# A change to a kernel

A Trainium2 kernel in raw Bass. Each change is traced through the code before it is run; then its result is given, and at the end why.

## The inputs

From the reference program:

~~~python
kernel_name = 'mk_decoder_preln_d1_seqx_r8_6d1da4'
~~~

The reference program's inputs, by name, type and shape:

~~~text
x: float32 [4, 512, 128]
ctx_1024: float32 [4, 77, 128]
mask_BxS2_ik0: int32 [4, 77]
L0_attn_Wq: float32 [128, 128]
L0_attn_bq: float32 [128]
L0_attn_Wk: float32 [128, 128]
L0_attn_bk: float32 [128]
L0_attn_Wv: float32 [128, 128]
L0_attn_bv: float32 [128]
L0_attn_Wo: float32 [128, 128]
L0_attn_bo: float32 [128]
L0_xattn_Wq: float32 [128, 128]
L0_xattn_bq: float32 [128]
L0_xattn_Wk: float32 [128, 128]
L0_xattn_bk: float32 [128]
L0_xattn_Wv: float32 [128, 128]
L0_xattn_bv: float32 [128]
L0_ffn_gate_weight: float32 [8, 128]
L0_ffn_w_gate: float32 [8, 64, 128]
L0_ffn_w_up: float32 [8, 64, 128]
L0_ffn_w_down: float32 [8, 128, 64]
L0_ffn_ws_gate: float32 [128, 128]
L0_ffn_ws_up: float32 [128, 128]
L0_ffn_ws_down: float32 [128, 128]
~~~

## The kernel

This version passes the check below. Parts that the changes do not touch are left out, as marked.

~~~python
from contextlib import ExitStack
import concourse.bass as bass
from concourse import mybir
ALU = mybir.AluOpType
ACT = mybir.ActivationFunctionType
AX_X = mybir.AxisListType.X
F32 = mybir.dt.float32
BF16 = mybir.dt.bfloat16
I32 = mybir.dt.int32
U32 = mybir.dt.uint32
P = 128
B = 4
N = 512
NT = N // P
H = 16
DK = P // H
NK = 77
E = 8
# ... lines 19 to 25 left out
EPS = 1e-5
ROUTE = 2.5
FAR = -1e30
MAX_TILES = [(qt, g, k) for qt, k in enumerate((4, 2, 1, 1)) for g in range(0, 4, k)]
NM = len(MAX_TILES)
XMAX_TILES = [(qt, h, n) for qt in range(NT) for h, n in ((0, 6), (6, 5), (11, 5))]
PIECES = ([[(g, 0, 0)] for g in range(4)]
# ... lines 33 to 35 left out
GROUPS = [(half, e) for half in range(2) for e in range(2)]
NG = len(GROUPS)
SLOTS = 3 * NG
STEPS = 4
HEAD = SLOTS // 3
TPG = len(PIECES)
TILES = TPG * NG
# ... lines 43 to 49 left out
def on_pool(t):
    return t % TPG not in ON_DVE
def applied_before(t, pool):
    return sum(on_pool(x) == pool for x in range(t))
# ... lines 54 to 57 left out
def set_tiles(s):
    return range(TPG * (s // 3) + SETS[s % 3][0], TPG * (s // 3) + SETS[s % 3][1])
def kind_of(t):
    return 0 if t % TPG < 4 else 1 if t % TPG < 8 else 2
def s_tiles(i, j):
    tiles = set_tiles(i)
    return tiles[j:j + 1] if i % 3 < 2 else tiles if j == 0 else ()
def maxima(i, j):
    if 5 <= i < 8:
        return GROUP_3.get((i, j), ())
    if i % 3 < 2:
        n = AHEAD + 5 * (i % 3) + j
        return tuple(range(n, min(n + 1 + (i % 3 == 0 and j == 3), NM)))
    return (j,)
def max_group(s, i):
    grp = i // 3 + 1 + (i % 3 == 2)
    return s + grp // NG, grp % NG
def max_stage(i, s):
    return not (s == B - 1 and i >= SLOTS - 4)
def run_slots(slot):
    for s in range(B):
        for i in range(SLOTS):
            slot(i, s=s, c=s - 1 if s else None, e=s - 2 if s > 1 and i < HEAD else None)
    for i in range(SLOTS):
        slot(i, c=B - 1, e=B - 2 if i < HEAD else None)
    for i in range(HEAD):
        slot(i, e=B - 1)
class Ring:
    def __init__(self, banks, ready, free):
        self.banks, self.ready, self.free, self.uses = banks, ready, free, {}
# ... lines 88 to 92 left out
    def freed(self, key):
        return self.free[self.uses[key] % len(self.banks)]
    def written(self, key):
        return self.uses[key] + 1
    def emptied(self, key):
        return self.uses[key] // len(self.banks) + 1
def decoder_layer(nc, x, ctx_in, mask, w, bias_cols, bias_rows, wgu, wd, gate, squares, decay, sel, iota,
# ... lines 100 to 103 left out
    with ctx:
        def sb(name, shape, dt=F32):
            return ctx.enter_context(nc.sbuf_tensor(name, shape, dt))
# ... lines 107 to 111 left out
        mask_scr = nc.dram_tensor("mask_scr", (NPART, B * NK), BF16, kind="Internal").ap()
        kx_scr = nc.dram_tensor("kx_scr", (NPART, P, B * NK), BF16, kind="Internal").ap()
# ... lines 114 to 116 left out
        bo2 = sb("bo2", [P, P])
        wgu_sb = sb("wgu_sb", [P, 2, FC * P])
        wd_sb = sb("wd_sb", [P, FC, P])
        gate_sb = sb("gate_sb", [P, E])
        id_f = sb("id_f", [P, P])
        id_b = sb("id_b", [P, P], BF16)
        diag_b = sb("diag_b", [P, 4, P], BF16)
# ... lines 124 to 130 stand in the diff
        mask_b = sb("mask_b", [B, NPART, NK], BF16)
        xin = [sb(f"xin{i}", [P, NT, P]) for i in range(2)]
# ... lines 133 to 139 stand in the diff
        xnT = sb("xnT", [P, N])
        qk_r = sb("qk_r", [P, 2, N])
        q_part = sb("q_part", [P, NPART, N], BF16)
        k_part = sb("k_part", [P, NPART, N], BF16)
        Qs = sb("Qs", [P, H, N], BF16)
        Ks = sb("Ks", [P, H, N], BF16)
        Vs = [sb(f"Vs{i}", [P, NT, H, 32]) for i in range(2)]
        mx = sb("mx", [P, NT, 4])
        mx_r = sb("mx_r", [P, NT, 4])
        mx_part = sb("mx_part", [P, NT, P // 4, 4], BF16)
        mxT = sb("mxT", [NPART * 4, N], BF16)
        Ps = sb("Ps", [P, TPG, N])
        Nh = sb("Nh", [P, 2, N])
        den = sb("den", [P, NT * 4, 2])
        at = sb("at", [P, NT, P])
        atT = sb("atT", [P, N])
        x1 = sb("x1", [P, NT, P])
        Kx_all = sb("Kx_all", [P, H * B * NK + P], BF16)
        Kx = Kx_all[:, 0:H * B * NK].rearrange("p (h t) -> p h t", h=H)
# ... lines 159 to 165 stand in the diff
        qx_part = sb("qx_part", [P, NPART, N], BF16)
        Qx = sb("Qx", [P, H, N], BF16)
        mxx = sb("mxx", [P, NT, H])
        mxx_r = sb("mxx_r", [P, NT, H])
        mxx_part = sb("mxx_part", [P, NT, P // H, H], BF16)
        mxxT = sb("mxxT", [NPART * H, N], BF16)
        Px = sb("Px", [P, 8, N])
        cin = Px[0:NK, 0, :].rearrange("p (b d) -> p b d", d=P)
        cT = Px[:, 1, 0:B * NK]
        kx_r = Px[:, 2, 0:B * NK]
        kx_part = Px[:, 3, 0:NPART * B * NK // 2].bitcast(BF16).rearrange("p (i t) -> p i t", i=NPART)
# ... lines 177 to 183 left out
        x2 = sb("x2", [P, NT, P])
# ... lines 185 to 193 left out
        comb_f = sb("comb_f", [P, NT, E])
        comb_r = sb("comb_r", [P, NT, E])
        comb_part = sb("comb_part", [P, NT, P // E, E], BF16)
# ... lines 197 to 202 left out
        yo = x2
        bank = [ctx.enter_context(nc.psum_tensor(f"bank{i}", [P, N], F32)) for i in range(8)]
# ... lines 205 to 234 left out
        s_ln = sem("s_ln")
        s_rstd = sem("s_rstd")
# ... lines 237 to 240 left out
        mx_split = sem("mx_split")
        exp_done = sem("exp_done")
        dec_pool = sem("dec_pool")
# ... lines 244 to 246 left out
        m_ready, m_free = sem("m_ready"), [sem("m_free0"), sem("m_free1")]
        sc_ready, sc_free = sem("sc_ready"), [sem("sc_free0"), sem("sc_free1")]
        sa_ready, sa_free = sem("sa_ready"), [sem("sa_free0")]
        x_ln = sem("x_ln")
        x_rstd = sem("x_rstd")
# ... lines 252 to 254 left out
        xmx_split = sem("xmx_split")
        xpv_done = sem("xpv_done")
        x_norm = sem("x_norm")
        g_step = sem("g_step")
# ... lines 259 to 261 left out
        sc = Ring(bank[0:2], sc_ready, sc_free)
        m = Ring(bank[2:4], m_ready, m_free)
        sa = Ring(bank[4:5], sa_ready, sa_free)
        cb = Ring(bank[5:7], c_ready, c_free)
# ... lines 266 to 268 left out
        def _(pe):
# ... lines 270 to 275 left out
            def turn(ps, src):
                for t in range(NT):
                    last = pe.transpose(ps[:, P * t:P * t + P], src(t), id_f[:, :])
                return last
            def s_front(b):
                pe.wait_ge(s_xn, b + 1)
                ps = use(m, ("xnT", b))
                turn(ps, lambda t: xn[:, t, :]).then_inc(m_ready, 1)
            def s_project(b):
                pe.wait_ge(m.freed(("xnT", b)), m.emptied(("xnT", b)))
                for name, i in (("q", WQ), ("k", WK)):
                    ps = use(m, (name, b))
                    mm(ps[:, :], w_sb[:, i, :], xnT[:, :]).then_inc(m_ready, 1)
            def s_values_in(b):
# ... lines 290 to 292 left out
                last.then_inc(m_ready, 1)
            def s_max(b, grp, n):
                half, e = GROUPS[grp]
                qt, g0, k = MAX_TILES[n]
                wd_ = P * (qt + 1)
                if n == 0 and b == 0 and half == 0:
                    pe.wait_ge(group_in[grp], 128)
                elif n == 0:
                    pe.wait_ge(stack_in[half], 128 * (b + half))
                ps = use(m, ("max", b, grp, n))
# ... lines 303 to 308 left out
                ins.then_inc(m_ready, 1)
            def s_max_turn(b, grp):
                pe.wait_ge(mx_split, 4 * (NG * b + grp) + 4)
                ps = use(m, ("turn", b, grp))
                for t in range(NT):
                    ins = pe.transpose(ps[:, P // 2 * t:P // 2 * (t + 1)].bitcast(BF16),
                                       mx_part[:, t].rearrange("p i h -> p (i h)"), id_b[:, :])
                ins.then_inc(m_ready, 1)
            def s_scores(b, t):
                half, e = GROUPS[t // TPG]
                if t % TPG == 0:
                    pe.wait_ge(max_row, 16 * (NG * b + t // TPG + 1))
                ps = use(sc, (b, t))
                for g, kt, c in PIECES[t % TPG]:
# ... lines 323 to 325 left out
            def s_values(b, s):
                half, e = GROUPS[s // 3]
                if s % 6 == 0:
                    pe.wait_ge(m.freed(("v", b)), m.emptied(("v", b)))
                    use(sa, (b, half))
                ps = sa.bank((b, half))
                done = TILES * b + TPG * (s // 3) + SETS[s % 3][1]
                pe.wait_ge(dec_pool, applied_before(done, True))
                pe.wait_ge(dec_dve, applied_before(done, False))
                pieces = [(i, *piece) for i in range(*SETS[s % 3]) for piece in PIECES[i]]
                for i, g, kt, c in sorted(pieces, key=lambda p: (p[2], p[1])):
                    h = head(half, e, g)
                    last = mm(ps[32 * g:32 * g + 32, P * kt:N], Vs[b % 2][:, kt, h, :], Ps[:, i, c:c + N - P * kt],
                              start=(e == 0 and kt == 0), stop=(e == 1 and kt == 2))
                last.then_inc(pv_done, 1)
            def s_tail(b, half):
                pe.wait_ge(sa_free[0], sa.emptied((b, half)))
                ps = use(cb, ("tail", b, half))
                turn(ps, lambda t: Nh[:, half, P * t:P * t + P]).then_inc(c_ready, 1)
            def s_at(b):
                pe.wait_ge(cb.freed(("tail", b, 1)), cb.emptied(("tail", b, 1)))
                ps = use(cb, ("at", b))
                turn(ps, lambda t: at[:, t, :]).then_inc(c_ready, 1)
            def s_out_proj(b):
                pe.wait_ge(cb.freed(("at", b)), cb.emptied(("at", b)))
# ... lines 351 to 359 left out
            def context():
                pe.wait_ge(ctx_in_s, 16)
                ps = use(cb, "ctx")
                for b in range(B):
                    last = pe.transpose(ps[:, NK * b:NK * b + NK], cin[:, b, :], id_f[0:NK, 0:NK])
                last.then_inc(c_ready, 1)
            def context_keys():
                pe.wait_ge(cb.freed("ctx"), cb.emptied("ctx"))
                ps = use(cb, "kx")
                mm(ps[:, 0:B * NK], w_sb[:, WXK, :], cT[:, :]).then_inc(c_ready, 1)
            def context_values():
                ps = use(cb, "vx")
                for b in range(B):
                    last = mm(ps[0:NK, P * b:P * b + P], cT[:, NK * b:NK * b + NK], w_sb[:, WXV, :])
                last.then_inc(c_ready, 1)
            def c_norm(b):
                pe.wait_ge(x_xn, 2 * b + 1)
                ps = use(cb, ("xn2T", b))
                turn(ps, lambda t: xn2[:, t, :]).then_inc(c_ready, 1)
            def c_queries(b):
                pe.wait_ge(cb.freed(("xn2T", b)), cb.emptied(("xn2T", b)))
                ps = use(cb, ("xq", b))
                mm(ps[:, :], w_sb[:, WXQ, :], xn2T[:, :]).then_inc(c_ready, 1)
            def c_max(b, n):
# ... lines 384 to 388 left out
                qt, h0, k = XMAX_TILES[n]
                ps = use(cb, ("xmax", b, n))
# ... lines 391 to 394 left out
            def c_max_turn(b):
                pe.wait_ge(xmx_split, 4 * b + 4)
                ps = use(cb, ("xturn", b))
                for t in range(NT):
                    ins = pe.transpose(ps[:, P // 2 * t:P // 2 * (t + 1)].bitcast(BF16),
                                       mxx_part[:, t].rearrange("p i h -> p (i h)"), id_b[:, :])
                ins.then_inc(c_ready, 1)
            def c_score(b, t):
# ... lines 403 to 406 left out
                at_ = (B * h + b) * NK
                mm(ps[:, :], Kx_all[:, at_:at_ + P], Qx[:, h, :]).then_inc(c_ready, 1)
            def c_values(b, v):
                if v == 0 and b == 0:
                    pe.wait_ge(cb.freed("vx"), cb.emptied("vx"))
                for t in range(4 * v, 4 * v + 4):
                    pe.wait_ge(cb.freed(("xs", b, t)), cb.emptied(("xs", b, t)))
# ... lines 414 to 420 left out
            def c_tail(b, half):
                pe.wait_ge(xa_free[0], xa.emptied((b, half)))
                ps = use(cb, ("xtail", b, half))
                turn(ps, lambda t: Nx[:, half, P * t:P * t + P]).then_inc(c_ready, 1)
            def experts_in(b):
# ... lines 426 to 430 left out
                turn(ps, lambda t: xe[:, t, :]).then_inc(c_ready, 1)
            def logits(b):
                pe.wait_ge(cb.freed(("xeT", b)), cb.emptied(("xeT", b)))
# ... lines 434 to 441 left out
            def weights(b):
                pe.wait_ge(g_step, 13 * b + 13)
                ps = use(cb, ("comb", b))
                for t in range(NT):
                    ins = pe.transpose(ps[:, P // 2 * t:P // 2 * (t + 1)].bitcast(BF16),
                                       comb_part[:, t].rearrange("p i e -> p (i e)"), id_b[:, :])
                ins.then_inc(c_ready, 1)
            def expert_weight(b, c):
                if c == 0:
                    pe.wait_ge(cb.freed(("comb", b)), cb.emptied(("comb", b)))
                ps = use(cb, ("wt", b, c))
                mm(ps[:, :], sel_b[:, c, :], combT[:, :]).then_inc(c_ready, 1)
            def expert_out(b, c):
                key = ("wt", b, c) if c < FC - 1 else ("up", b, c)
                pe.wait_ge(cb.freed(key), cb.emptied(key))
# ... lines 457 to 464 left out
            def slot(i, s=None, c=None, e=None):
                for j in range(STEPS):
                    at_ = (i, j)
                    if s is not None:
                        for t in s_tiles(i, j):
# ... lines 470 to 474 left out
                        if at_ == (10, 3) and s < B - 1:
# ... lines 476 to 478 left out
                        if s < B - 1:
# ... lines 480 to 496 left out
                    if c is not None:
# ... lines 498 to 521 left out
                    if e is not None:
# ... lines 523 to 555 left out
            for n in range(NM):
# ... lines 557 to 564 left out
        def _(sp):
# ... lines 566 to 582 left out
            def first_stacks(grp):
                sp.wait_ge(scr_out, 32)
                hs = heads(*GROUPS[grp])
                for s in range(NPART):
                    sp.dma_start(*stack_cols(Qs, q_scr, DK * NPART * s, 0, DK * NPART, hs)).then_inc(group_in[grp], 16)
                for row, at_, n in key_rows():
                    sp.dma_start(*stack_cols(Ks, k_scr, row, at_, n, hs)).then_inc(group_in[grp], 16)
            def stacks_in(b, half):
                if b:
                    sp.wait_ge(sc_ready, sc.written((b - 1, TILES // 2 * (half + 1) - 1)))
# ... lines 593 to 597 left out
            def s_max_rows(b, grp):
                key = ("turn", b, grp)
                sp.wait_ge(m.freed(key), m.emptied(key))
                sp.dma_start(Qs[KM:P, heads(*GROUPS[grp]), :], mxT[:, :]).then_inc(max_row, 16)
            def load_x(b):
# ... lines 603 to 605 left out
                sp.dma_start(xin[b % 2][:, :, :], x_v[b]).then_inc(x_in[b % 2], 16)
            def x_keys():
# ... lines 608 to 616 left out
                for i in range(NPART):
                    sp.dma_start(Kx[KX + i:KX + i + 1, :, :],
                                 mask_scr[i:i + 1].unsqueeze(1).broadcast_to([1, H, B * NK])).then_inc(mask_rows, 16)
# ... lines 620 to 627 left out
            def c_max_rows(b):
                key = ("xturn", b)
                sp.wait_ge(cb.freed(key), cb.emptied(key))
                sp.dma_start(Qx[KM:P, :, :], mxxT[:, :]).then_inc(xmax_row, 16)
            def store_y(b):
                sp.wait_ge(xa_free[0], xa.emptied(("y", b)))
                sp.dma_start(out_v[b], yo[:, :, :]).then_inc(y_out, 16)
            def slot(i, s=None, c=None, e=None):
                if s is not None:
                    if s < B - 1 and i == 6:
                        parts_out(s + 1)
                    if i == 2 and 1 <= s < B - 1:
# ... lines 640 to 642 left out
                if c is not None:
                    if i == 3:
                        x_queries(c)
                if s is not None and s < B - 1 and i == 6:
                    stacks_in(s + 1, 0)
                if s is not None and i % 3 == 1 and not (s == B - 1 and i == 10):
                    s_max_rows(s + (i == 10), (i // 3 + 1) % NG)
                if s == 0 and i == 5:
                    x_keys()
                if c is not None and i == 6:
                    c_max_rows(c)
                if e is not None and i == HEAD - 1:
# ... lines 655 to 661 left out
            sp.dma_start(dec[:, :, :], decay).then_inc(dec_in, 16)
# ... lines 663 to 673 left out
            sp.dma_start(Kx[KM:P, :, :], ones_b[:, 0:B * NK].unsqueeze(1).broadcast_to([NPART, H, B * NK]))\
# ... lines 675 to 680 left out
            s_max_rows(0, 0)
            sp.dma_start(iota_sb[:, :], iota).then_inc(ffn_in, 16)
            sp.dma_start(gate_sb[:, :], gate).then_inc(ffn_in, 16)
            sp.dma_start(wd_sb[:, :, :], wd.rearrange("c f h -> f c h")).then_inc(ffn_in, 16)
            for i in range(2):
                sp.dma_start(wgu_sb[:, i, :], wgu[i]).then_inc(ffn_in, 16)
            run_slots(slot)
# ... lines 688 to 696 stand in the diff
                else:
                    pool.wait_ge(cb.freed("bo2"), cb.emptied("bo2"))
                pool.wait_ge(x_in[b % 2], 16 * (b // 2 + 1))
# ... lines 700 to 712 stand in the diff
                pool.wait_ge(cb.freed("bo2"), cb.emptied("bo2"))
# ... lines 714 to 735 stand in the diff
            s_norm_step(0)
            pool.memset(Vs[0][:, :, :, :], 0.0)
            pool.memset(mx_part[:, :, :, :], 0.0).then_inc(pre_pool, 1)
            pool.wait_ge(pre_pool, 3)
            for e in range(2):
                last = pool.memset(Vs[0][:, :, e:H:2, 16 + 8 * e:24 + 8 * e], 1.0)
# ... lines 742 to 746 left out
            pool.memset(sel_b[:, :, :], 0.0)
            for part in (mxx_part, comb_part):
                pool.memset(part[:, :, :, :], 0.0)
            pool.memset(Vx[:, :, :, :], 0.0).then_inc(pre_pool, 1)
            pool.wait_ge(pre_pool, 6)
            for e in range(2):
# ... lines 753 to 758 stand in the diff
        def _(act):
# ... lines 760 to 767 stand in the diff
                    last = act.activation(xn[:, t, :], xin[b % 2][:, t, :], ACT.Identity, bias=nmr[:, t:t + 1],
                                          scale=rstd[:, t:t + 1])
                last.then_inc(s_xn, 1)
            def s_front(b):
                act.wait_ge(m_ready, m.written(("xnT", b)))
                copy(xnT[:, :], m.bank(("xnT", b))[:, :]).then_inc(m.freed(("xnT", b)), 1)
            def s_queries_keys(b):
                for i, name, part in ((0, "q", q_part), (1, "k", k_part)):
                    act.wait_ge(m_ready, m.written((name, b)))
                    act.wait_ge(scr_out, 32 * b)
                    act.activation(part[:, 0, :], m.bank((name, b))[:, :], ACT.Identity, bias=bcol[:, i:i + 1])\
                       .then_inc(s_p0, 1)
            def s_values_in(b):
                act.wait_ge(m_ready, m.written(("v", b)))
# ... lines 782 to 785 left out
                for e in range(2):
                    src = m.bank(("v", b))[:, :].rearrange("p (t g e d) -> p t g e d", t=NT, e=2, d=DK)[:, :, :, e, :]
                    last = copy(Vs[b % 2][:, :, e:H:2, DK * e:DK * e + DK], src)
                last.then_inc(m.freed(("v", b)), 1)
            def s_max_row(b, grp):
                key = ("turn", b, grp)
                act.wait_ge(m_ready, m.written(key))
                act.wait_ge(max_row, 16 * (NG * b + grp))
                copy(mxT[:, :], m.bank(key)[0:NPART * 4, 0:N // 2].bitcast(BF16)).then_inc(m.freed(key), 1)
            def s_exp(b, i, t):
                act.wait_ge(sc_ready, sc.written((b, t)))
                act.wait_ge(pv_done, max(SLOTS * b + i - 2, 0))
                act.activation(Ps[:, t % TPG, :], sc.bank((b, t))[:, :], ACT.Exp, scale=SCALE)\
                   .then_inc(sc.freed((b, t)), 1)
            def s_out(b, half):
                act.wait_ge(pv_done, SLOTS * b + 6 * half + 6)
                if b:
                    act.wait_ge(c_ready, cb.written(("tail", b - 1, half)))
                copy(Nh[:, half, :], sa.bank((b, half))[:, :]).then_inc(sa_free[0], 1)
            def s_at(b):
                act.wait_ge(c_ready, cb.written(("at", b)))
                copy(atT[:, :], cb.bank(("at", b))[:, :]).then_inc(cb.freed(("at", b)), 1)
            def context():
                act.wait_ge(c_ready, cb.written("ctx"))
                copy(cT[:, :], cb.bank("ctx")[:, 0:B * NK]).then_inc(cb.freed("ctx"), 1)
            def context_keys():
                act.wait_ge(c_ready, cb.written("kx"))
# ... lines 813 to 820 stand in the diff
                last.then_inc(x_xn, 1)
            def c_norm(b):
                act.wait_ge(c_ready, cb.written(("xn2T", b)))
                copy(xn2T[:, :], cb.bank(("xn2T", b))[:, :]).then_inc(cb.freed(("xn2T", b)), 1)
            def c_queries(b):
                act.wait_ge(c_ready, cb.written(("xq", b)))
# ... lines 827 to 829 left out
            def c_max_row(b):
                key = ("xturn", b)
                act.wait_ge(c_ready, cb.written(key))
                act.wait_ge(xmax_row, 16 * b)
                copy(mxxT[:, :], cb.bank(key)[0:NPART * H, 0:N // 2].bitcast(BF16)).then_inc(cb.freed(key), 1)
            def c_exp(b, t):
                key = ("xs", b, t)
                act.wait_ge(c_ready, cb.written(key))
                act.wait_ge(pre_pool, 8)
                act.wait_ge(xpv_done, 4 * b + max(t // 4 - 1, 0))
                act.activation(Px[0:NK, t % 8, :], cb.bank(key)[0:NK, :], ACT.Exp, scale=SCALE)\
                   .then_inc(cb.freed(key), 1)
            def c_out(b, half):
# ... lines 843 to 850 stand in the diff
                last.then_inc(x_xn, 1)
            def experts_in(b):
                act.wait_ge(c_ready, cb.written(("xeT", b)))
                copy(xeT[:, :], cb.bank(("xeT", b))[:, :]).then_inc(cb.freed(("xeT", b)), 1)
            def logits(b):
                key = ("logits", b)
                act.wait_ge(c_ready, cb.written(key))
                act.activation(eg[:, :, :], cb.bank(key)[:, 0:NT * E].rearrange("p (t e) -> p t e", e=E),
                               ACT.Exp, scale=-1.0).then_inc(cb.freed(key), 1)
            def expert(b, c):
                act.wait_ge(c_ready, cb.written(("gate", b, c)))
                if c > 1:
                    act.wait_ge(cb.freed(("gate", b, c - 2)), cb.emptied(("gate", b, c - 2)))
                act.activation(th[:, c % 2, :], cb.bank(("gate", b, c))[:, :], ACT.Tanh, scale=0.5)\
                   .then_inc(tanh_done, 1)
            def weights(b):
                key = ("comb", b)
                act.wait_ge(c_ready, cb.written(key))
                copy(combT[0:NPART * E, :], cb.bank(key)[0:NPART * E, 0:N // 2].bitcast(BF16)).then_inc(cb.freed(key), 1)
            def slot(i, s=None, c=None, e=None):
                for j in range(STEPS):
                    at_ = (i, j)
                    if s is not None:
                        for t in s_tiles(i, j):
                            s_exp(s, i, t)
                        if at_ == (10, 3) and s < B - 1:
# ... lines 877 to 881 left out
                        elif s < B - 1:
# ... lines 883 to 895 left out
                    if c is not None:
# ... lines 897 to 916 left out
                    if e is not None:
# ... lines 918 to 934 left out
            s_norm_apply(0)
            s_front(0)
            act.wait_ge(w_in, 16 * 2)
            s_queries_keys(0)
            s_values_in(0)
            s_max_row(0, 0)
# ... lines 941 to 947 stand in the diff
                dve.wait_ge(steps, at_ + 1)
# ... lines 949 to 966 stand in the diff
                    key = (name, b)
                    dve.wait_ge(s_p0, 2 * b + 1 + i)
                    dve.scalar_tensor_tensor(qk_r[:, i, :], m.bank(key)[:, :], bcol[:, i:i + 1], part[:, 0, :],
                                             ALU.add, ALU.subtract).then_inc(m.freed(key), 1)
                for i, name, part in ((0, "q", q_part), (1, "k", k_part)):
                    dve.wait_ge(m.freed((name, b)), m.emptied((name, b)))
                    dve.tensor_copy(part[:, 1, :], qk_r[:, i, :]).then_inc(s_split, 1)
                for i, part in ((0, q_part), (1, k_part)):
                    dve.wait_ge(s_split, 4 * b + 1 + i)
                    dve.tensor_tensor(part[:, 2, :], qk_r[:, i, :], part[:, 1, :], ALU.subtract)\
                       .then_inc(s_split, 1)
            def s_max(b, grp, n):
                key = ("max", b, grp, n)
                qt, g, k = MAX_TILES[n]
                dve.wait_ge(m_ready, m.written(key))
                if n == 0:
                    dve.wait_ge(mx_split, 4 * (NG * b + grp))
# ... lines 984 to 1011 stand in the diff
                dve.reciprocal(d[:, :, :], v[:, :, 16:32:8]).then_inc(steps, 1)
                dve.wait_ge(steps, steps_at + 1)
                for e in range(2):
                    to = dst[:, :, 64 * half:64 * half + 64].rearrange("p t (g c) -> p t g c", g=4)
                    last = dve.tensor_tensor(to[:, :, :, DK * e:DK * e + DK],
                                             v[:, :, DK * e:DK * e + DK].rearrange("p (t g) d -> p t g d", g=4),
                                             d[:, :, e:e + 1].rearrange("p (t g) o -> p t g o", g=4)
                                             .broadcast_to([P, NT, 4, DK]), ALU.mult)
                last.then_inc(cb.freed(key), 1)
            def s_tail(b, half):
                if half:
                    dve.wait_ge(cb.freed(("tail", b, 0)), cb.emptied(("tail", b, 0)))
                elif b:
                    dve.wait_ge(c_ready, cb.written(("at", b - 1)))
                normalise(half, ("tail", b, half), den, at, s_norm, 2 * b + half)
            def s_result(b):
                key = ("out", b)
                dve.wait_ge(c_ready, cb.written(key))
# ... lines 1030 to 1032 left out
                dve.tensor_tensor(x1[:, :, :], cb.bank(key)[:, :].rearrange("p (t d) -> p t d", d=P),
                                  xb[:, :, :], ALU.add).then_inc(cb.freed(key), 1)
            def output_bias():
                dve.wait_ge(c_ready, cb.written("bo2"))
                dve.wait_ge(w2_in, 16 * 2)
                dve.tensor_tensor(bo2[:, :], cb.bank("bo2")[:, 0:P], brow[:, 0, :], ALU.add)\
                   .then_inc(cb.freed("bo2"), 1)
            def context_keys():
                dve.wait_ge(kx_p0, 1)
                dve.scalar_tensor_tensor(kx_r[:, :], cb.bank("kx")[:, 0:B * NK], bcol[:, 3:4], kx_part[:, 0, :],
                                         ALU.add, ALU.subtract).then_inc(cb.freed("kx"), 1)
                dve.wait_ge(cb.freed("kx"), cb.emptied("kx"))
                dve.tensor_copy(kx_part[:, 1, :], kx_r[:, :]).then_inc(kx_split, 1)
                dve.wait_ge(kx_split, 1)
                dve.tensor_tensor(kx_part[:, 2, :], kx_r[:, :], kx_part[:, 1, :], ALU.subtract).then_inc(kx_split, 2)
            def context_values():
                dve.wait_ge(c_ready, cb.written("vx"))
                dve.wait_ge(pre_pool, 7)
                dve.wait_ge(w2_in, 16 * 2)
                for e in range(2):
                    src = cb.bank("vx")[0:NK, :].rearrange("p (b g e d) -> p b g e d", b=B, e=2, d=DK)[:, :, :, e, :]
                    bv = brow[0:NK, 1:2, :].rearrange("p o (g e d) -> p o g e d", e=2, d=DK)[:, :, :, e, :]\
                        .broadcast_to([NK, B, H // 2, DK])
                    last = dve.tensor_tensor(Vx[0:NK, :, e:H:2, DK * e:DK * e + DK], src, bv, ALU.add)
                last.then_inc(cb.freed("vx"), 1)
            def mask_parts():
                dve.wait_ge(mask_in, 32)
                dve.tensor_scalar(mask_s[:, 0, :], mask_i[:, :], 1.0, 10000.0 / SCALE,
                                  ALU.subtract, ALU.mult).then_inc(mask_step, 1)
                dve.wait_ge(mask_step, 1)
                dve.tensor_copy(mask_b[:, 0, :], mask_s[:, 0, :]).then_inc(mask_step, 1)
                dve.wait_ge(mask_step, 2)
                dve.tensor_tensor(mask_s[:, 1, :], mask_s[:, 0, :], mask_b[:, 0, :], ALU.subtract)\
                   .then_inc(mask_step, 1)
                dve.wait_ge(mask_step, 3)
                dve.tensor_copy(mask_b[:, 1, :], mask_s[:, 1, :]).then_inc(mask_step, 1)
                dve.wait_ge(mask_step, 4)
                dve.tensor_tensor(mask_b[:, 2, :], mask_s[:, 1, :], mask_b[:, 1, :], ALU.subtract)\
# ... lines 1071 to 1079 stand in the diff
                dve.scalar_tensor_tensor(qx_r, cb.bank(key)[:, :], bcol[:, 2:3], qx_part[:, 0, :],
                                         ALU.add, ALU.subtract).then_inc(cb.freed(key), 1)
                dve.wait_ge(cb.freed(key), cb.emptied(key))
                dve.tensor_copy(qx_part[:, 1, :], qx_r).then_inc(x_split, 1)
                dve.wait_ge(x_split, 2 * b + 1)
                dve.tensor_tensor(qx_part[:, 2, :], qx_r, qx_part[:, 1, :], ALU.subtract)\
                   .then_inc(x_split, 1)
            def c_max(b, n):
                key = ("xmax", b, n)
                qt, h, k = XMAX_TILES[n]
# ... lines 1090 to 1100 stand in the diff
                normalise(half, ("xtail", b, half), denx, atx, x_norm, 3 * b + half)
            def c_result(b):
                dve.wait_ge(cb.freed(("xtail", b, 1)), cb.emptied(("xtail", b, 1)))
# ... lines 1104 to 1112 stand in the diff
                dve.tensor_scalar(sg[:, :, :], eg[:, :, :], 1.0, None, ALU.add).then_inc(g_step, 1)
                dve.wait_ge(g_step, at_ + 1)
                dve.reciprocal(eg[:, :, :], sg[:, :, :]).then_inc(g_step, 1)
                dve.wait_ge(g_step, at_ + 2)
                for t in range(NT):
                    last = dve.max(top[:, t, :], eg[:, t, :])
                last.then_inc(g_step, 1)
                dve.wait_ge(g_step, at_ + 3)
                for t in range(NT):
                    dve.max_index(topi[:, t, :], top[:, t, :], eg[:, t, :])
                dve.scalar_tensor_tensor(wsum[:, :, :], top[:, :, 0:1], 1e-20, top[:, :, 1:2], ALU.add, ALU.add)\
                   .then_inc(g_step, 1)
            def routing_weights(b):
# ... lines 1126 to 1128 left out
                dve.wait_ge(g_step, at_ + 4)
                dve.tensor_copy(topf[:, :, :], topi[:, :, 0:2])
                dve.reciprocal(wsum[:, :, :], wsum[:, :, :]).then_inc(g_step, 1)
                dve.wait_ge(g_step, at_ + 5)
                dve.scalar_tensor_tensor(topw[:, :, :], top[:, :, 0:2], ROUTE, wsum[:, :, :].broadcast_to([P, NT, 2]),
                                         ALU.mult, ALU.mult).then_inc(g_step, 1)
                for k in range(2):
                    last = dve.tensor_tensor(hot[:, k], iota_sb[:, :].unsqueeze(1).broadcast_to([P, NT, E]),
                                             topf[:, :, k:k + 1].broadcast_to([P, NT, E]), ALU.is_equal)
                last.then_inc(g_step, 1)
                dve.wait_ge(g_step, at_ + 7)
                for k in range(2):
                    last = dve.tensor_tensor(comb[:, k], hot[:, k], topw[:, :, k:k + 1].broadcast_to([P, NT, E]),
                                             ALU.mult)
# ... lines 1143 to 1152 stand in the diff
                dve.wait_ge(tanh_done, FC * b + c + 1)
                dve.scalar_tensor_tensor(ga[:, :], th[:, c % 2, :], 1.0, cb.bank(("gate", b, c))[:, :],
                                         ALU.add, ALU.mult).then_inc(cb.freed(("gate", b, c)), 1)
                dve.wait_ge(c_ready, cb.written(("up", b, c)))
                dve.wait_ge(cb.freed(("gate", b, c)), cb.emptied(("gate", b, c)))
                dve.scalar_tensor_tensor(hm[:, c, :], ga[:, :], 0.5, cb.bank(("up", b, c))[:, :],
                                         ALU.mult, ALU.mult).then_inc(cb.freed(("up", b, c)), 1)
            def expert_weight(b, c):
                if c < FC - 1:
                    key = ("wt", b, c)
                    dve.wait_ge(c_ready, cb.written(key))
                    dve.wait_ge(cb.freed(("up", b, c)), cb.emptied(("up", b, c)))
                    dve.tensor_tensor(hm[:, c, :], hm[:, c, :], cb.bank(key)[:, :], ALU.mult)\
                       .then_inc(cb.freed(key), 1)
            def result(b):
                dve.wait_ge(xa_ready, b + 1)
                dve.tensor_tensor(yo[:, :, :], xa.bank(("y", b))[:, :].rearrange("p (t d) -> p t d", d=P), x2[:, :, :],
                                  ALU.add).then_inc(xa_free[0], 1)
            def slot(i, s=None, c=None, e=None):
                for j in range(STEPS):
                    at_ = (i, j)
                    if s is not None:
# ... lines 1175 to 1177 left out
                        if j == 0 and i % 3:
                            s_decay(s, set_tiles(i - 1)[-1])
                        if at_ == (5, 3) and s < B - 1:
                            s_front(s + 1)
                        if at_ == (7, 2):
                            s_tail(s, 0)
# ... lines 1184 to 1191 stand in the diff
                                dve.wait_ge(w2_in, 16 * 2)
                                dve.tensor_copy(bv_b[:, :], bcol[:, 4:5].broadcast_to([P, P])).then_inc(bias_sum, 1)
                                dve.wait_ge(pre_pool, 7)
                                dve.tensor_copy(sel_b[0:NPART * E, :, :], sel_f[:, :, :]).then_inc(consts, 1)
                            elif at_ == (4, 3):
                                output_bias()
                                context_keys()
                                context_values()
                    if c is not None:
                        for n in X_MAX.get(at_, ()):
                            c_max(c, n)
                        if at_ == (0, 3):
                            s_tail(c, 1)
# ... lines 1205 to 1223 stand in the diff
                        elif at_ == (1, 1):
# ... lines 1225 to 1232 stand in the diff
                            expert_weight(e, 0)
                        elif at_ == (2, 2):
                            expert(e, 2)
                            expert_weight(e, 1)
                        elif at_ == (2, 3):
                            expert_weight(e, 2)
                        elif at_ == (3, 0):
                            expert(e, 3)
                        elif at_ == (3, 1):
                            expert_weight(e, 3)
                        elif at_ == (3, 2):
                            expert(e, 4)
                        elif at_ == (3, 3):
# ... lines 1246 to 1252 stand in the diff
            dve.tensor_copy(diag_b[:, :, :], diag_f[:, :].unsqueeze(1).broadcast_to([P, 4, P])).then_inc(consts, 1)
            dve.wait_ge(w_in, 32)
            s_front(0)
            dve.wait_ge(pre_pool, 3)
            for n in range(NM):
                s_max(0, 0, n)
# ... lines 1259 to 1261 left out
def kernel(**inputs):
# ... lines 1263 to 1295 left out
    out = nc.dram_tensor("out", (B, N, P), F32, kind="ExternalOutput").ap()
    decoder_layer(nc, out=out, **args)
    return run(nc, [arrays], core_ids=[0]).results[0]["out"]
~~~

## The check

Each version is built for the chip and then run in the instruction-level simulator with its race detector on. The run must end, and the outputs must be finite and agree with the reference within bounds. A version can fail by a data race, a semaphore race, a deadlock, NaN or inf, wrong values, a read of memory that it has not written, or a refusal by the build. The simulator fills memory that was never written with NaN and refuses most reads of bytes that still belong to an earlier tile.

## Change 1, to the kernel above

~~~diff
--- before.py
+++ after.py
@@ -124,7 +124,6 @@
         dec = sb("dec", [P, 3, N])
         sel_b = sb("sel_b", [P, 4, P], BF16)
         iota_sb = sb("iota_sb", [P, E])
-        half_pow = sb("half_pow", [P, NT])
         ones_b = sb("ones_b", [NPART, N], BF16)
         mask_i = sb("mask_i", [B, NK], I32)
         mask_s = sb("mask_s", [B, 2, NK])
@@ -133,7 +132,6 @@
         xb = sb("xb", [P, NT, P])
         stats = sb("stats", [P, NT, 6])
         mv = sb("mv", [P, NT, 2])
-        ve = sb("ve", [P, NT])
         rstd = sb("rstd", [P, NT])
         nmr = sb("nmr", [P, NT])
         xn = sb("xn", [P, NT, P])
@@ -159,7 +157,6 @@
         Vx = sb("Vx", [P, B, H, 32])
         statsx = sb("statsx", [P, NT, 6])
         mvx = sb("mvx", [P, NT, 2])
-        vex = sb("vex", [P, NT])
         rstdx = sb("rstdx", [P, NT])
         nmrx = sb("nmrx", [P, NT])
         xn2, xn2T, qx_r = xn, xnT, qk_r[:, 0, :]
@@ -688,9 +685,13 @@
             sp.wait_ge(y_out, 16 * B)
         @block.gpsimd
         def _(pool):
+            def norm_scale(mv_, r, nm, ready, at_, steps, steps_at):
+                pool.wait_ge(ready, at_)
+                pool.tensor_scalar(r[:, :], mv_[:, :, 1], EPS, -0.5, ALU.add, ALU.pow).then_inc(steps, 1)
+                pool.wait_ge(steps, steps_at + 1)
+                pool.scalar_tensor_tensor(nm[:, :], mv_[:, :, 0], -1.0, r[:, :], ALU.mult, ALU.mult).then_inc(steps, 1)
             def s_norm_step(b):
-                pool.wait_ge(s_ln, 4 * b + 3)
-                pool.tensor_tensor(rstd[:, :], ve[:, :], half_pow[:, :], ALU.pow).then_inc(s_rstd, 1)
+                norm_scale(mv, rstd, nmr, s_ln, 2 * b + 2, s_rstd, 2 * b)
             def s_bias(b):
                 if b:
                     pool.wait_ge(cb.freed(("out", b - 1)), cb.emptied(("out", b - 1)))
@@ -700,13 +701,37 @@
                 pool.tensor_tensor(xb[:, :, :], xin[b % 2][:, :, :], bo2[:, :].unsqueeze(1).broadcast_to([P, NT, P]),
                                    ALU.add).then_inc(xb_done, 1)
             def x_norm_step(b, k):
-                pool.wait_ge(x_ln, 8 * b + 4 * k + 3)
-                pool.tensor_tensor(rstdx[:, :], vex[:, :], half_pow[:, :], ALU.pow).then_inc(x_rstd, 1)
-            def decay_tiles(b, s):
-                for t in filter(on_pool, set_tiles(s)):
-                    pool.wait_ge(sc.freed((b, t)), sc.emptied((b, t)))
-                    pool.tensor_tensor(Ps[:, t % TPG, :], Ps[:, t % TPG, :], dec[:, kind_of(t), :],
-                                       ALU.mult).then_inc(dec_pool, 1)
+                norm_scale(mvx, rstdx, nmrx, x_ln, 4 * b + 2 * k + 2, x_rstd, 4 * b + 2 * k)
+            def s_decay(b, t):
+                pool.wait_ge(sc.freed((b, t)), sc.emptied((b, t)))
+                pool.tensor_tensor(Ps[:, t % TPG, :], Ps[:, t % TPG, :], dec[:, kind_of(t), :],
+                                   ALU.mult).then_inc(dec_pool, 1)
+            def split(src, rest, part, steps, at_):
+                pool.tensor_copy(part[:, :, 0, :], src[:, :, :]).then_inc(steps, 1)
+                pool.wait_ge(steps, at_ + 1)
+                pool.tensor_tensor(rest[:, :, :], src[:, :, :], part[:, :, 0, :], ALU.subtract).then_inc(steps, 1)
+                pool.wait_ge(steps, at_ + 2)
+                pool.tensor_copy(part[:, :, 1, :], rest[:, :, :]).then_inc(steps, 1)
+                pool.wait_ge(steps, at_ + 3)
+                pool.tensor_tensor(part[:, :, 2, :], rest[:, :, :], part[:, :, 1, :], ALU.subtract)\
+                   .then_inc(steps, 1)
+            def s_max_split(b, grp):
+                for n in (NM - 2, NM - 1):
+                    key = ("max", b, grp, n)
+                    pool.wait_ge(m.freed(key), m.emptied(key))
+                if b or grp:
+                    before = ("turn", b, grp - 1) if grp else ("turn", b - 1, NG - 1)
+                    pool.wait_ge(m_ready, m.written(before))
+                split(mx, mx_r, mx_part, mx_split, 4 * (NG * b + grp))
+            def c_max_split(b):
+                for n in range(len(XMAX_TILES) - 2, len(XMAX_TILES)):
+                    key = ("xmax", b, n)
+                    pool.wait_ge(cb.freed(key), cb.emptied(key))
+                split(mxx, mxx_r, mxx_part, xmx_split, 4 * b)
+            def routing_split(b):
+                at_ = 13 * b
+                pool.wait_ge(g_step, at_ + 9)
+                split(comb_f, comb_r, comb_part, g_step, at_ + 9)
             def clear_scratch():
                 pool.wait_ge(consts, 2)
                 pool.wait_ge(kscr_out, 16)
@@ -714,22 +739,32 @@
                 pool.wait_ge(cb.freed("vx"), cb.emptied("vx"))
                 pool.memset(Px[:, :, :], 0.0).then_inc(pre_pool, 1)
             def slot(i, s=None, c=None, e=None):
-                if c is not None and i == 2:
-                    x_norm_step(c, 0)
-                if s is not None:
-                    decay_tiles(s, i)
-                    if i == 3 and s < B - 1:
-                        s_norm_step(s + 1)
-                if c is not None:
-                    if i == 11:
-                        x_norm_step(c, 1)
-                if s is not None and i == 5:
-                    s_bias(s)
-                if s == 0 and i == 9:
-                    clear_scratch()
+                for j in range(STEPS):
+                    at_ = (i, j)
+                    if s is not None:
+                        for t in filter(on_pool, s_tiles(i, j)):
+                            s_decay(s, t)
+                        if at_ == (10, 2) and s < B - 1:
+                            s_max_split(s + 1, 0)
+                        elif at_ in ((1, 3), (4, 3), (7, 3)):
+                            s_max_split(s, i // 3 + 1)
+                        if at_ == (3, 3) and s < B - 1:
+                            s_norm_step(s + 1)
+                        if at_ == (5, 3):
+                            s_bias(s)
+                        if s == 0 and at_ == (9, 3):
+                            clear_scratch()
+                    if c is not None:
+                        if at_ == (2, 0):
+                            x_norm_step(c, 0)
+                        elif at_ == (6, 1):
+                            c_max_split(c)
+                        elif at_ == (11, 3):
+                            x_norm_step(c, 1)
+                    if e is not None and at_ == (1, 3):
+                        routing_split(e)
             def zero(stack):
                 return pool.memset(stack[:, :, :].rearrange("p h t -> p (h t)").bitcast(F32), 0.0)
-            pool.memset(half_pow[:, :], -0.5)
             pool.memset(ones_b[:, :], 1.0).then_inc(pre_pool, 1)
             zero(Qs).then_inc(pre_pool, 1)
             pool.wait_ge(pre_pool, 2)
@@ -753,6 +788,7 @@
                 pool.memset(Vs[1][:, :, e:H:2, 16 + 8 * e:24 + 8 * e], 1.0)
                 last = pool.memset(Vx[:, :, e:H:2, 16 + 8 * e:24 + 8 * e], 1.0)
             last.then_inc(pre_pool, 1)
+            s_max_split(0, 0)
             pool.wait_ge(dec_in, 16)
             run_slots(slot)
         @block.scalar
@@ -760,8 +796,7 @@
             def copy(dst, src):
                 return act.activation(dst, src, ACT.Copy)
             def s_norm_apply(b):
-                act.wait_ge(s_ln, 4 * b + 4)
-                act.wait_ge(s_rstd, b + 1)
+                act.wait_ge(s_rstd, 2 * b + 2)
                 if b:
                     act.wait_ge(m_ready, m.written(("xnT", b - 1)))
                 for t in range(NT):
@@ -813,8 +848,7 @@
                 act.activation(kx_part[:, 0, :], cb.bank("kx")[:, 0:B * NK], ACT.Identity, bias=bcol[:, 3:4])\
                    .then_inc(kx_p0, 1)
             def c_norm_apply(b):
-                act.wait_ge(x_ln, 8 * b + 4)
-                act.wait_ge(x_rstd, 2 * b + 1)
+                act.wait_ge(x_rstd, 4 * b + 2)
                 for t in range(NT):
                     last = act.activation(xn2[:, t, :], x1[:, t, :], ACT.Identity, bias=nmrx[:, t:t + 1],
                                           scale=rstdx[:, t:t + 1])
@@ -843,8 +877,7 @@
                 act.wait_ge(xpv_done, 4 * b + 2 * half + 2)
                 copy(Nx[:, half, :], xa.bank((b, half))[:, :]).then_inc(xa_free[0], 1)
             def experts_apply(b):
-                act.wait_ge(x_ln, 8 * b + 8)
-                act.wait_ge(x_rstd, 2 * b + 2)
+                act.wait_ge(x_rstd, 4 * b + 4)
                 for t in range(NT):
                     last = act.activation(xe[:, t, :], x2[:, t, :], ACT.Identity, bias=nmrx[:, t:t + 1],
                                           scale=rstdx[:, t:t + 1])
@@ -941,7 +974,7 @@
             run_slots(slot)
         @block.vector
         def _(dve):
-            def norm_stats(src, st, mv_, ve_, steps, at_):
+            def norm_stats(src, st, mv_, steps, at_):
                 for t in range(NT):
                     last = dve.bn_stats(st[:, t, :], src[:, t, :])
                 last.then_inc(steps, 1)
@@ -949,18 +982,11 @@
                 for t in range(NT):
                     last = dve.bn_aggr(mv_[:, t, :], st[:, t, :])
                 last.then_inc(steps, 1)
-                dve.wait_ge(steps, at_ + 2)
-                dve.tensor_scalar(ve_[:, :], mv_[:, :, 1], EPS, None, ALU.add).then_inc(steps, 1)
-            def norm_shift(mv_, r, nm, steps, scale_sem, scale_at):
-                dve.wait_ge(scale_sem, scale_at)
-                dve.scalar_tensor_tensor(nm[:, :], mv_[:, :, 0], -1.0, r[:, :], ALU.mult, ALU.mult).then_inc(steps, 1)
             def s_stats(b):
                 dve.wait_ge(x_in[b % 2], 16 * (b // 2 + 1))
                 if b:
                     dve.wait_ge(s_xn, b)
-                norm_stats(xin[b % 2], stats, mv, ve, s_ln, 4 * b)
-            def s_shift(b):
-                norm_shift(mv, rstd, nmr, s_ln, s_rstd, b + 1)
+                norm_stats(xin[b % 2], stats, mv, s_ln, 2 * b)
             def s_front(b):
                 dve.wait_ge(scr_out, 32 * b)
                 for i, name, part in ((0, "q", q_part), (1, "k", k_part)):
@@ -984,28 +1010,12 @@
                 w_ = P * (qt + 1)
                 dve.tensor_reduce(mx[:, qt, g:g + k], m.bank(key)[:, 0:k * w_].rearrange("p (h k) -> p h k", k=w_),
                                   axis=AX_X, op=ALU.max, negate=True).then_inc(m.freed(key), 1)
-                if n == NM - 1:
-                    for other in (("max", b, grp, n - 1), key):
-                        dve.wait_ge(m.freed(other), m.emptied(other))
-                    if b or grp:
-                        before = ("turn", b, grp - 1) if grp else ("turn", b - 1, NG - 1)
-                        dve.wait_ge(m_ready, m.written(before))
-                    split(mx, mx_r, mx_part, mx_split, 4 * (NG * b + grp))
             def s_decay(b, t):
                 if b == 0 and t == ON_DVE[0]:
                     dve.wait_ge(dec_in, 16)
                 dve.wait_ge(sc.freed((b, t)), sc.emptied((b, t)))
                 dve.tensor_tensor(Ps[:, t % TPG, :], Ps[:, t % TPG, :], dec[:, kind_of(t), :],
                                   ALU.mult).then_inc(dec_dve, 1)
-            def split(src, rest, part, steps, at_):
-                dve.tensor_copy(part[:, :, 0, :], src[:, :, :]).then_inc(steps, 1)
-                dve.wait_ge(steps, at_ + 1)
-                dve.tensor_tensor(rest[:, :, :], src[:, :, :], part[:, :, 0, :], ALU.subtract).then_inc(steps, 1)
-                dve.wait_ge(steps, at_ + 2)
-                dve.tensor_copy(part[:, :, 1, :], rest[:, :, :]).then_inc(steps, 1)
-                dve.wait_ge(steps, at_ + 3)
-                dve.tensor_tensor(part[:, :, 2, :], rest[:, :, :], part[:, :, 1, :], ALU.subtract)\
-                   .then_inc(steps, 1)
             def normalise(half, key, d, dst, steps, steps_at):
                 v = cb.bank(key)[:, :].rearrange("p (u c) -> p u c", c=32)
                 dve.wait_ge(c_ready, cb.written(key))
@@ -1071,9 +1081,7 @@
                    .then_inc(mask_step, 1)
             def c_stats(b):
                 dve.wait_ge(cb.freed(("out", b)), cb.emptied(("out", b)))
-                norm_stats(x1, statsx, mvx, vex, x_ln, 8 * b)
-            def c_shift(b):
-                norm_shift(mvx, rstdx, nmrx, x_ln, x_rstd, 2 * b + 1)
+                norm_stats(x1, statsx, mvx, x_ln, 4 * b)
             def c_front(b):
                 key = ("xq", b)
                 dve.wait_ge(x_p0, b + 1)
@@ -1090,11 +1098,6 @@
                 dve.wait_ge(c_ready, cb.written(key))
                 dve.tensor_reduce(mxx[:, qt, h:h + k], cb.bank(key)[:, 0:k * NK].rearrange("p (h k) -> p h k", k=NK),
                                   axis=AX_X, op=ALU.max, negate=True).then_inc(cb.freed(key), 1)
-            def c_max_split(b):
-                for n in range(len(XMAX_TILES) - 2, len(XMAX_TILES)):
-                    key = ("xmax", b, n)
-                    dve.wait_ge(cb.freed(key), cb.emptied(key))
-                split(mxx, mxx_r, mxx_part, xmx_split, 4 * b)
             def c_tail(b, half):
                 if half:
                     dve.wait_ge(cb.freed(("xtail", b, 0)), cb.emptied(("xtail", b, 0)))
@@ -1104,9 +1107,7 @@
                 dve.wait_ge(y_out, 16 * b)
                 dve.tensor_tensor(x2[:, :, :], x1[:, :, :], atx[:, :, :], ALU.add).then_inc(x_norm, 1)
                 dve.wait_ge(x_norm, 3 * b + 3)
-                norm_stats(x2, statsx, mvx, vex, x_ln, 8 * b + 4)
-            def c_result_shift(b):
-                norm_shift(mvx, rstdx, nmrx, x_ln, x_rstd, 2 * b + 2)
+                norm_stats(x2, statsx, mvx, x_ln, 4 * b + 2)
             def routing(b):
                 at_ = 13 * b
                 dve.wait_ge(cb.freed(("logits", b)), cb.emptied(("logits", b)))
@@ -1143,10 +1144,6 @@
                 last.then_inc(g_step, 1)
                 dve.wait_ge(g_step, at_ + 8)
                 dve.tensor_tensor(comb_f[:, :, :], comb[:, 0], comb[:, 1], ALU.add).then_inc(g_step, 1)
-            def routing_split(b):
-                at_ = 13 * b
-                dve.wait_ge(g_step, at_ + 9)
-                split(comb_f, comb_r, comb_part, g_step, at_ + 9)
             def expert(b, c):
                 if c:
                     dve.wait_ge(cb.freed(("up", b, c - 1)), cb.emptied(("up", b, c - 1)))
@@ -1184,8 +1181,6 @@
                         if s < B - 1:
                             if at_ == (2, 2):
                                 s_stats(s + 1)
-                            elif at_ == (4, 0):
-                                s_shift(s + 1)
                         if s == 0:
                             if at_ == (2, 0):
                                 mask_parts()
@@ -1205,19 +1200,13 @@
                         elif at_ == (1, 3):
                             s_result(c)
                             c_stats(c)
-                        elif at_ == (2, 2):
-                            c_shift(c)
                         elif at_ == (3, 3):
                             c_front(c)
-                        elif at_ == (6, 1):
-                            c_max_split(c)
                         elif at_ == (11, 0):
                             c_tail(c, 0)
                         elif at_ == (11, 1):
                             c_tail(c, 1)
                             c_result(c)
-                        elif at_ == (11, 3):
-                            c_result_shift(c)
                     if e is not None:
                         if at_ == (1, 0):
                             routing(e)
@@ -1225,8 +1214,6 @@
                             expert(e, 0)
                         elif at_ == (1, 2):
                             routing_weights(e)
-                        elif at_ == (1, 3):
-                            routing_split(e)
                         elif at_ == (2, 0):
                             expert(e, 1)
                         elif at_ == (2, 1):
@@ -1246,7 +1233,6 @@
                             result(e)
             dve.memset(Ks[P // 2:P, :, :].rearrange("p h t -> p (h t)").bitcast(F32), 0.0).then_inc(pre_dve, 1)
             s_stats(0)
-            s_shift(0)
             dve.wait_ge(id_in, 16)
             dve.wait_ge(diag_in, 16)
             dve.tensor_copy(id_b[:, :], id_f[:, :])
~~~

### Trace

1. Hunks in order.
- Buffers: `half_pow`, `ve`, `vex` go.
- Pool: `norm_scale` is added (a `tensor_scalar` add/pow, then a `scalar_tensor_tensor` for `nmr`), on `s_rstd`/`x_rstd`. `s_decay` becomes per tile. `split`, `s_max_split`, `c_max_split`, `routing_split` arrive and touch `mx`, `mxx`, `comb_f`, their parts, `mx_split`, `xmx_split`, `g_step`.
- Pool `slot` is stepped by j; the `half_pow` memset goes; `s_max_split(0, 0)` joins the prologue.
- ACT: three waits change to `s_rstd` 2b+2, `x_rstd` 4b+2 and 4b+4.
- DVE: `norm_stats` loses its third operation; the shifts and splits go; `s_ln` falls to 2 per batch and `x_ln` to 4; the slot calls and `s_shift(0)` go.

2. Self-attention norm counts. `norm_stats(xin[b % 2], stats, mv, s_ln, 2 * b)` raises `s_ln` to 2b+1 and 2b+2. Pool waits for 2b+2, raises `s_rstd` to 2b+1, waits 2b+1, then raises it to 2b+2. ACT waits for 2b+2. For b=0 this is 2/1/2, for b=3 it is 8/7/8. The counts agree.

3. Can `mv`, `rstd` or `nmr` be overwritten early? `s_stats(b)` has `dve.wait_ge(s_xn, b)`. ACT reaches that increment only after `s_rstd` 2b, so Pool has read `mv` and ACT has read `rstd` and `nmr` of b-1. Pool's next write waits on the `s_ln` that follows. Closed by `s_xn`.

4. Cross norm counts. `c_stats` gives `x_ln` 4b+1, 4b+2; `c_result` gives 4b+3, 4b+4. Pool k=0 waits 4b+2 with `x_rstd` base 4b; k=1 waits 4b+4 with base 4b+2. ACT waits 4b+2 and 4b+4. For b=2, k=1: ready 12, base 10, ACT 12. They agree.

5. The removed `c_result_shift` made DVE wait for Pool. Does anything now keep `c_stats(b+1)` from overwriting `mvx` while Pool still reads it for (b, k=1)? In that stage c=b+1 and e=b. DVE runs `routing(e)` at (1, 0), before `c_stats(c)` at (1, 3). `routing` waits `cb.freed(("logits", b))`, raised by ACT's exp. ACT's exp waits PE's logits, which follow `xeT`, made from `xe`, written by `experts_apply` after `x_rstd` 4b+4. Thus both Pool reads and ACT's reads of `rstdx`/`nmrx` are finished. Within a batch, `c_result` waits for the `xtail` chain, which passes through the queries and `c_norm_apply`. Both directions are ordered.

6. `mx`. Pool waits for `m.freed` of tiles 9 and 10 (NM = 1+2+4+4 = 11). DVE queues are strict FIFO by the Trainium skill's ScalarE and PSUM texts, and those waits are on the attached increments of the last reductions. The next write: `if n == 0: dve.wait_ge(mx_split, 4 * (NG * b + grp))`, so group 1 starts after value 4, group 2 after 8, and the first group of batch 1 after 16. That means the whole previous split is complete. This wait, redundant earlier on one engine, now carries the order and is still there.

7. `mx_part` and `mx_r`. Before rewriting `mx_part`, Pool waits `m_ready` for the previous turn, the same wait DVE had. Inside `split` each dependent pair is separated by `steps` at_+1, +2, +3, so the Trainium skill's GPSIMD warning that consecutive Pool instructions are no barrier is satisfied; the partitions are also the same on both sides. `mx_r` is rewritten after at_+1, which needs all four earlier increments. The `mx_part` memset is waited for by `pre_pool` 3, those of `mxx_part` and `comb_part` by `pre_pool` 6, on Pool itself before any split.

8. `mxx`. DVE's next batch writes it without an explicit wait on `xmx_split`. Is it ordered? Between them DVE runs `c_tail(b, 0)`, waiting `c_ready` for `xtail`. That needs PE's cross scores and values, which come after PE's `c_max_turn(b)`, whose `pe.wait_ge(xmx_split, 4 * b + 4)` covers the split. PE is in order, so its `c_ready` reaching DVE implies the split. For `mxx_part`, Pool's split of b+1 waits DVE's reductions of batch b+1, which follow PE's later maxima, after the turn of b. Closed.

9. `g_step` now has two incrementing engines. DVE's steps are sg 1, reciprocal 2, max 3, wsum 4, reciprocal 5, topw 6, hot 7, comb 8, comb_f 9; Pool waits for 9 and adds 10 to 13. Could DVE's next batch increment meet Pool's waits? DVE's `expert_weight(b, 0)` waits for the `wt` matmul, which needs `combT`, hence PE `weights`, hence 13b+13. DVE reaches `routing(b+1)` after that. No increment overlaps, and `comb_f` is safe by the same chain. `mx_split` and `xmx_split` have Pool alone.

10. Decay coverage. Old code decayed the whole set per slot. `s_tiles` gives one tile per step for i%3 below 2 and the whole set at j=0 otherwise, the same function ACT uses for exp. With `filter(on_pool, ...)` the tile order is unchanged, so `applied_before` counts hold. `SETS` is left out, but sets wider than four would already lose ACT's exps.

11. Deadlock by Pool's in-order stream. Maxima: i=0 takes n from AHEAD to AHEAD+4, i=1 from AHEAD+5, i=2 takes n=j; with four ahead, the last tile of group 1 falls at (1, 1), and Pool splits at (1, 3). DVE's next n=0 is at (2, 0). Before the split Pool must decay the tile of (1, 2), whose scores and exp come first in PE's and ACT's own steps. A cycle would need PE to issue the turn before the scores of (1, 2); the PE lines with the turn are left out. For (10, 2) the visible special step on PE and ACT is (10, 3), consistent with a turn just after the split.

12. Other blocking points. `x_norm_step(c, 0)` at (2, 0) now follows the slot-2 decays, which need ACT's exps at (2, 0); ACT runs its s branch before c. `s_norm_step` at (3, 3) needs `s_stats` at DVE (2, 2). `c_max_split` at (6, 1) matches the old DVE step. `routing_split` at (1, 3) needs DVE (1, 2), and DVE at (2, 0) does not precede it. `x_norm_step(c, 1)` at (11, 3) needs DVE (11, 1). The last batch does groups 1 to 3 only, matching `max_stage`. In the prologue Pool raises `pre_pool` 3 before it waits on DVE's maxima. No cycle in the printed lines.

13. Legality. All new Pool operands are SBUF, among them `mv`, `mx`, `mxx`, `comb_f` and the parts; none is PSUM. `pow` was already used on Pool in a tensor-tensor form. The Trainium skill does not say whether `scalar_tensor_tensor` or a two-operator `tensor_scalar` is accepted on GpSimd; that is a residual build risk. (var + EPS)^-0.5 and -mean times rstd equal the old values. SBUF shrinks.

14. Weighing. The riskiest access is DVE's rewrite of `mvx` in the next batch after the removed shift wait; `routing`'s wait on the freed logits bank closes it. Remaining risk lies in unseen turn positions and Pool opcode acceptance. The forecast is that the version passes.

Verdict before the run: it passes the check (chance of passing: 83 in 100).

### Result

The version was refused by the build.

~~~text
AssertionError: tensor_scalar on nc.gpsimd: op0=add and op1=pow must each be one of bypass, add, subtract, mult, max, min, is_equal, is_gt, is_ge, is_le, is_lt, the Pool engine's TENSOR_SCALAR op set (neuron-cc: NCC_IXCG966 "Instruction engine check failed (Pool)"; a bit-vector op pair is a Vector-engine-only form there, NCC_IBIR766). not_equal and the bit-vector ops run on nc.vector.tensor_scalar; divide, pow, mod and abs_max on neither engine's tensor_scalar
  line 686, in decoder_layer: @block.gpsimd
  line 771, in _: s_norm_step(0)
  line 694, in s_norm_step: norm_scale(mv, rstd, nmr, s_ln, 2 * b + 2, s_rstd, 2 * b)
  line 690, in norm_scale: pool.tensor_scalar(r[:, :], mv_[:, :, 1], EPS, -0.5, ALU.add, ALU.pow).then_inc(steps, 1)
~~~

## Trying a fix

The build refuses `tensor_scalar` on `nc.gpsimd` because `op1=pow` is outside Pool's TENSOR_SCALAR set; `op0=add` is inside it. The new line `pool.tensor_scalar(r[:, :], mv_[:, :, 1], EPS, -0.5, ALU.add, ALU.pow)` sets it off, reached first from `s_norm_step(0)`; `x_norm_step` shares it. Step 13 doubted the two-operator form but took `pow` as settled by its tensor-tensor form, which is another instruction. The message rules `pow` out on DVE's `tensor_scalar` too, so the repair tried here goes back to Pool's former `tensor_tensor` with `half_pow`, preceded by a waited-for EPS addition. That makes three counted steps per norm. `scalar_tensor_tensor` is not judged by this message and no printed Pool line used it before; negating the mean beside the addition avoids depending on it.

~~~diff
--- before.py
+++ after.py
@@ -125,4 +125,5 @@
         sel_b = sb("sel_b", [P, 4, P], BF16)
         iota_sb = sb("iota_sb", [P, E])
+        half_pow = sb("half_pow", [P, NT])
         ones_b = sb("ones_b", [NPART, N], BF16)
         mask_i = sb("mask_i", [B, NK], I32)
@@ -688,9 +689,12 @@
             def norm_scale(mv_, r, nm, ready, at_, steps, steps_at):
                 pool.wait_ge(ready, at_)
-                pool.tensor_scalar(r[:, :], mv_[:, :, 1], EPS, -0.5, ALU.add, ALU.pow).then_inc(steps, 1)
+                pool.tensor_scalar(r[:, :], mv_[:, :, 1], EPS, None, ALU.add)
+                pool.tensor_scalar(nm[:, :], mv_[:, :, 0], -1.0, None, ALU.mult).then_inc(steps, 1)
                 pool.wait_ge(steps, steps_at + 1)
-                pool.scalar_tensor_tensor(nm[:, :], mv_[:, :, 0], -1.0, r[:, :], ALU.mult, ALU.mult).then_inc(steps, 1)
+                pool.tensor_tensor(r[:, :], r[:, :], half_pow[:, :], ALU.pow).then_inc(steps, 1)
+                pool.wait_ge(steps, steps_at + 2)
+                pool.tensor_tensor(nm[:, :], nm[:, :], r[:, :], ALU.mult).then_inc(steps, 1)
             def s_norm_step(b):
-                norm_scale(mv, rstd, nmr, s_ln, 2 * b + 2, s_rstd, 2 * b)
+                norm_scale(mv, rstd, nmr, s_ln, 2 * b + 2, s_rstd, 3 * b)
             def s_bias(b):
                 if b:
@@ -702,5 +706,5 @@
                                    ALU.add).then_inc(xb_done, 1)
             def x_norm_step(b, k):
-                norm_scale(mvx, rstdx, nmrx, x_ln, 4 * b + 2 * k + 2, x_rstd, 4 * b + 2 * k)
+                norm_scale(mvx, rstdx, nmrx, x_ln, 4 * b + 2 * k + 2, x_rstd, 6 * b + 3 * k)
             def s_decay(b, t):
                 pool.wait_ge(sc.freed((b, t)), sc.emptied((b, t)))
@@ -766,4 +770,5 @@
             def zero(stack):
                 return pool.memset(stack[:, :, :].rearrange("p h t -> p (h t)").bitcast(F32), 0.0)
+            pool.memset(half_pow[:, :], -0.5)
             pool.memset(ones_b[:, :], 1.0).then_inc(pre_pool, 1)
             zero(Qs).then_inc(pre_pool, 1)
@@ -797,5 +802,5 @@
                 return act.activation(dst, src, ACT.Copy)
             def s_norm_apply(b):
-                act.wait_ge(s_rstd, 2 * b + 2)
+                act.wait_ge(s_rstd, 3 * b + 3)
                 if b:
                     act.wait_ge(m_ready, m.written(("xnT", b - 1)))
@@ -849,5 +854,5 @@
                    .then_inc(kx_p0, 1)
             def c_norm_apply(b):
-                act.wait_ge(x_rstd, 4 * b + 2)
+                act.wait_ge(x_rstd, 6 * b + 3)
                 for t in range(NT):
                     last = act.activation(xn2[:, t, :], x1[:, t, :], ACT.Identity, bias=nmrx[:, t:t + 1],
@@ -878,5 +883,5 @@
                 copy(Nx[:, half, :], xa.bank((b, half))[:, :]).then_inc(xa_free[0], 1)
             def experts_apply(b):
-                act.wait_ge(x_rstd, 4 * b + 4)
+                act.wait_ge(x_rstd, 6 * b + 6)
                 for t in range(NT):
                     last = act.activation(xe[:, t, :], x2[:, t, :], ACT.Identity, bias=nmrx[:, t:t + 1],
~~~

Pool's `tensor_scalar` now uses only add and mult, and `pow` returns to the form that built before. Counts become 3b+1 to 3b+3 on `s_rstd` and 6b+3k+1 to 6b+3k+3 on `x_rstd`, matching ACT's new waits. `half_pow` is covered by `pre_pool` 2 and takes space the kernel had before. A deadlock or race in the moved splits could have been hidden by the refusal; that is the larger remaining risk, though a pass is likelier. Chance of passing: 80 in 100.

The patched version passed the check.

The run confirms that the build accepts the three-step `norm_scale` and that the moved splits pass with it; the patched version was not run on a chip. The patch cures the fault. It gives up removing `half_pow` and finishing each norm in two counted steps, adding a wait. Both norms share the helper. Whether Pool's `scalar_tensor_tensor` had to go is untested, since no run tried that hunk alone.

## Why change 1 failed

The rule that decides the case comes from the build's message: an operator must belong to the set of the instruction that carries it, on the engine that runs it. Acceptance in another instruction does not carry over. Before the change the operators were kept apart: DVE ran the addition alone with `ALU.add`, and Pool raised the sum to the power in a separate instruction, against a constant tile.

On a chip. The build refuses this version, so no program exists and nothing reaches a chip.

The trace in hindsight. Step 13 went wrong. It touched the right line and doubted the opcode and its operator count, but took `pow` in op1 as settled by Pool's `tensor_tensor`.

The printed diff gave the hint: the removed code held a constant tile `half_pow` of -0.5 and a separate `ALU.add` step, an odd arrangement if one scalar instruction could do both. No printed line of the code states the operator set itself, so the code alone made this a strong suspicion.

Step 14's forecast of a pass was false: it listed Pool opcode acceptance as a remaining risk and gave it too little weight. Step 6 named the wrong page for a rule that holds: the Trainium skill states the strict FIFO of the VectorE queue on its TensorE and PSUM pages. Step 11 followed the maxima through slots 0 to 2 alone; slots 5 to 7 go by `GROUP_3`, whose lines are left out. The patched version passed with the moved splits in place, so step 11's reading that they do not deadlock held.

To carry over. When a change moves an operator into another instruction, or onto another engine, check it against that instruction's own set on that engine: acceptance of `pow` in `tensor_tensor` on Pool says nothing about `tensor_scalar`.
